# Ordering of the second normalisation's x2n buffer against the row copy on the scalar engine, in a pipelined layernorm, scan and top-2 MoE kernel

A Trainium2 kernel in raw Bass, reviewed for correctness before it was run.

## The reference

~~~python
import numpy as np
import jax
import jax.numpy as jnp
def _softmax(x, axis=-1):
    return jax.nn.softmax(x, axis=axis)
def _gelu(x):
    return jax.nn.gelu(x, approximate=True)
def _silu(x):
    return jax.nn.silu(x)
def _sigmoid(x):
    return jax.nn.sigmoid(x)
def _layernorm(x, axis=-1, eps=1e-05):
    m = jnp.mean(x, axis=axis, keepdims=True)
    v = jnp.var(x, axis=axis, keepdims=True)
    return (x - m) / jnp.sqrt(v + eps)
def _scatter_add(tgt, idx, src, axis=0):
    return tgt.at[idx].add(src)
def _segment_sum(src, seg, n):
    return jax.ops.segment_sum(src, seg, n)
kernel_name = 'mk_seq_preln_d1_jaxref_r4_a699bd'
def setup_inputs(seed: int=0):
    np.random.seed(seed)
    _w = jnp.asarray
    def _L0_attn_setup():
        import jax, jax.numpy as jnp
        import numpy as np
        from jax import lax
        DIM = 256
        B, N = (4, 1024)
        def _rmsnorm(x, gamma):
            scale = jnp.asarray(x.shape[-1], x.dtype) ** 0.5
            norm = jnp.sqrt(jnp.sum(x * x, axis=-1, keepdims=True))
            return x / jnp.maximum(norm, 1e-12) * scale * gamma
        key = jax.random.key(seed)
        k1, k2 = jax.random.split(key)
        x = jax.random.normal(k1, (B, N, DIM), dtype=jnp.float32)
        w_qkva = jax.random.normal(k2, (3 * DIM, DIM), dtype=jnp.float32) * DIM ** (-0.5)
        gamma = jnp.ones((DIM,), dtype=jnp.float32)
        return {'x': x, 'w_qkva': w_qkva, 'gamma': gamma}
    _L0_attn_in = _L0_attn_setup()
    def _L0_ffn_setup():
        import jax, jax.numpy as jnp
        import numpy as np
        B, L, M = (4, 512, 256)
        G, E = (8, 8)
        CAP_FACTOR = 2.0
        def _ffn_size(m, widening=8.0):
            f = int(widening * m) * 2 // 3
            return f + (8 - f) % 8
        H = _ffn_size(M)
        def _gating_top2(logits, C):
            Gd, Sd, Ed = logits.shape
            raw = jax.nn.softmax(logits, axis=-1)
            idx1 = jnp.argmax(raw, axis=-1)
            m1 = jax.nn.one_hot(idx1, Ed, dtype=logits.dtype)
            gate1 = jnp.sum(raw * m1, axis=-1)
            rest = raw * (1.0 - m1)
            idx2 = jnp.argmax(rest, axis=-1)
            m2 = jax.nn.one_hot(idx2, Ed, dtype=logits.dtype)
            gate2 = jnp.sum(rest * m2, axis=-1)
            p1 = jnp.cumsum(m1, axis=-2) - m1
            m1 = m1 * (p1 < C).astype(m1.dtype)
            p1 = jnp.sum(p1 * m1, axis=-1)
            m1_flat = jnp.sum(m1, axis=-1)
            m1_count = jnp.sum(m1, axis=-2)
            p2 = jnp.cumsum(m2, axis=-2) - m2 + m1_count[:, None, :]
            m2 = m2 * (p2 < C).astype(m2.dtype)
            p2 = jnp.sum(p2 * m2, axis=-1)
            m2_flat = jnp.sum(m2, axis=-1)
            gate1 = gate1 * m1_flat
            gate2 = gate2 * m2_flat
            c1 = (gate1[..., None] * jax.nn.one_hot(idx1, Ed, dtype=jnp.float32))[..., None] * jax.nn.one_hot(p1.astype(jnp.int32), C, dtype=jnp.float32)[:, :, None, :]
            c2 = (gate2[..., None] * jax.nn.one_hot(idx2, Ed, dtype=jnp.float32))[..., None] * jax.nn.one_hot(p2.astype(jnp.int32), C, dtype=jnp.float32)[:, :, None, :]
            combine = (c1 + c2).astype(logits.dtype)
            dispatch = (combine != 0).astype(logits.dtype)
            return (dispatch, combine)
        key = jax.random.key(seed)
        k0, k1, k2, k3, k4 = jax.random.split(key, 5)
        return {'inputs': jax.random.normal(k0, (B, L, M), jnp.float32), 'router_w': jax.random.normal(k1, (M, E), jnp.float32) * 0.02, 'w0_kernel': jax.random.normal(k2, (E, M, H), jnp.float32) * 0.02, 'w1_kernel': jax.random.normal(k3, (E, M, H), jnp.float32) * 0.02, 'wo_kernel': jax.random.normal(k4, (E, H, M), jnp.float32) * 0.02}
    _L0_ffn_in = _L0_ffn_setup()
    _d = {'L0_attn_x': _L0_attn_in['x'], 'L0_attn_w_qkva': _L0_attn_in['w_qkva'], 'L0_attn_gamma': _L0_attn_in['gamma'], 'L0_ffn_router_w': _L0_ffn_in['router_w'], 'L0_ffn_w0_kernel': _L0_ffn_in['w0_kernel'], 'L0_ffn_w1_kernel': _L0_ffn_in['w1_kernel'], 'L0_ffn_wo_kernel': _L0_ffn_in['wo_kernel']}
    _x0 = _d['L0_attn_x']
    _d['L0_attn_x'] = jax.random.normal(jax.random.fold_in(jax.random.key(seed), 1), (8, 1024, 256), dtype=_x0.dtype)
    del _x0
    return _d
def reference(L0_attn_x, L0_attn_w_qkva, L0_attn_gamma, L0_ffn_router_w, L0_ffn_w0_kernel, L0_ffn_w1_kernel, L0_ffn_wo_kernel):
    def _L0_attn_ref(x, w_qkva, gamma):
        import jax, jax.numpy as jnp
        import numpy as np
        from jax import lax
        DIM = 256
        B, N = (4, 1024)
        def _rmsnorm(x, gamma):
            scale = jnp.asarray(x.shape[-1], x.dtype) ** 0.5
            norm = jnp.sqrt(jnp.sum(x * x, axis=-1, keepdims=True))
            return x / jnp.maximum(norm, 1e-12) * scale * gamma
        h = _rmsnorm(x, gamma)
        qkva = jnp.einsum('bnd,ed->bne', h, w_qkva)
        q, kv, a = jnp.split(qkva, 3, axis=-1)
        a = jax.nn.sigmoid(a)
        def binary_operator(e_i, e_j):
            a_i, kv_i = e_i
            a_j, kv_j = e_j
            return (a_j * a_i, a_j * kv_i + kv_j)
        _, y = lax.associative_scan(binary_operator, (a, kv), axis=1)
        return q * y
    def _L0_ffn_ref(inputs, router_w, w0_kernel, w1_kernel, wo_kernel):
        import jax, jax.numpy as jnp
        import numpy as np
        B, L, M = (4, 512, 256)
        G, E = (8, 8)
        CAP_FACTOR = 2.0
        def _ffn_size(m, widening=8.0):
            f = int(widening * m) * 2 // 3
            return f + (8 - f) % 8
        H = _ffn_size(M)
        def _gating_top2(logits, C):
            Gd, Sd, Ed = logits.shape
            raw = jax.nn.softmax(logits, axis=-1)
            idx1 = jnp.argmax(raw, axis=-1)
            m1 = jax.nn.one_hot(idx1, Ed, dtype=logits.dtype)
            gate1 = jnp.sum(raw * m1, axis=-1)
            rest = raw * (1.0 - m1)
            idx2 = jnp.argmax(rest, axis=-1)
            m2 = jax.nn.one_hot(idx2, Ed, dtype=logits.dtype)
            gate2 = jnp.sum(rest * m2, axis=-1)
            p1 = jnp.cumsum(m1, axis=-2) - m1
            m1 = m1 * (p1 < C).astype(m1.dtype)
            p1 = jnp.sum(p1 * m1, axis=-1)
            m1_flat = jnp.sum(m1, axis=-1)
            m1_count = jnp.sum(m1, axis=-2)
            p2 = jnp.cumsum(m2, axis=-2) - m2 + m1_count[:, None, :]
            m2 = m2 * (p2 < C).astype(m2.dtype)
            p2 = jnp.sum(p2 * m2, axis=-1)
            m2_flat = jnp.sum(m2, axis=-1)
            gate1 = gate1 * m1_flat
            gate2 = gate2 * m2_flat
            c1 = (gate1[..., None] * jax.nn.one_hot(idx1, Ed, dtype=jnp.float32))[..., None] * jax.nn.one_hot(p1.astype(jnp.int32), C, dtype=jnp.float32)[:, :, None, :]
            c2 = (gate2[..., None] * jax.nn.one_hot(idx2, Ed, dtype=jnp.float32))[..., None] * jax.nn.one_hot(p2.astype(jnp.int32), C, dtype=jnp.float32)[:, :, None, :]
            combine = (c1 + c2).astype(logits.dtype)
            dispatch = (combine != 0).astype(logits.dtype)
            return (dispatch, combine)
        Bb, Ll, Mm = inputs.shape
        S = Bb * Ll // G
        x = inputs.reshape(G, S, Mm)
        logits = jnp.einsum('GSM,ME->GSE', x, router_w)
        cap = int(CAP_FACTOR * S / E)
        C = (cap + 3) // 4 * 4
        dispatch, combine = _gating_top2(logits, C)
        expert_inputs = jnp.einsum('GSEC,GSM->EGCM', dispatch, x)
        layer_w0 = jnp.einsum('EGCM,EMH->EGCH', expert_inputs, w0_kernel)
        layer_w1 = jnp.einsum('EGCM,EMH->EGCH', expert_inputs, w1_kernel)
        hidden = jax.nn.gelu(layer_w0, approximate=True) * layer_w1
        expert_outputs = jnp.einsum('EGCH,EHM->EGCM', hidden, wo_kernel)
        out = jnp.einsum('EGCM,GSEC->GSM', expert_outputs, combine)
        return out.reshape(Bb, Ll, Mm)
    x = L0_attn_x
    x = x + _L0_attn_ref(_layernorm(x, axis=-1), L0_attn_w_qkva, L0_attn_gamma)
    x = x + _L0_ffn_ref(_layernorm(x, axis=-1), L0_ffn_router_w, L0_ffn_w0_kernel, L0_ffn_w1_kernel, L0_ffn_wo_kernel)
    return x
_drawn_inputs = setup_inputs
def setup_inputs(seed=0):
    import zlib
    import numpy as np
    out = dict(_drawn_inputs(seed))
    spreads = {'L0_attn_gamma': (1.0, 0.2)}
    factors = {'L0_ffn_router_w': 8.0,
     'L0_ffn_w0_kernel': 8.0,
     'L0_ffn_w1_kernel': 8.0,
     'L0_ffn_wo_kernel': 8.0}
    for name, (base, spread) in spreads.items():
        noise = np.random.default_rng([zlib.crc32(name.encode()), seed]).standard_normal(out[name].shape)
        drawn = base * np.exp(spread * noise) if base else spread * noise
        out[name] = jnp.asarray(drawn.astype(out[name].dtype))
    for name, factor in factors.items():
        out[name] = (out[name] * factor).astype(out[name].dtype)
    return out
~~~

## The kernel before

This version failed with a data race:

~~~text
RaceCondition: Single-core race (core 0)
WRITE(x2n) without proper synchronization with prior op READ(x2n) which is Activation instruction #230, but this WRITE is only synchronized with Activation instructions through #229.
Prior Instruction I-1337 : ACT Activation wait:S[norm2]>=14 out=[dt.float32@rows_set:[[2080, 128], [260, 8], [1, 256]]] in=[dt.float32@x2n_set:[[2048, 128], [1, 2048]], 0, 1, 0] func=ActivationFunctionType.Copy  update:S[rows_x]++1
Current Instruction I-1340 : ACT Activation wait:S[t2]>=13 out=[dt.float32@x2n_set:[[2048, 128], [1, 256]]] in=[dt.float32@xring_set+2048:[[6176, 128], [1, 256]], dt.float32@nb2_set:[[8, 128], [1, 1]], dt.float32@sc2_set:[[8, 128], [1, 1]], 0] func=ActivationFunctionType.Identity 
~~~

Parts that the change does not touch are left out, as marked.

~~~python
from contextlib import ExitStack
import numpy as np
import concourse.bass as bass
from concourse import mybir
F32 = mybir.dt.float32
F32R = mybir.dt.float32r
BF16 = mybir.dt.bfloat16
I32 = mybir.dt.int32
ALU = mybir.AluOpType
ACT = mybir.ActivationFunctionType
AXX = mybir.AxisListType.X
P = 128
PREPARE = 6
LN_EPS = 1e-5
NORM_MIN = 1e-12
FREE_SCATTER = 1
FREE_MUL = 2
FREE_DOWN = 3
FREE_ROWS = 2
class Turn:
    def __init__(self, value, least=None):
        self.value = value
# ... lines 23 to 45 left out
def build(nc, x_in, w_qkva, gamma_in, router_in, w0_in, w1_in, wo_in, out):
    G, S, D = x_in.shape
    E, _, H = w0_in.shape
    CAP = (2 * S // E + 3) // 4 * 4
    KD = D // P
    TILES = S // P
    HT = TILES // 2
    T = HT * P
    NCH = 3 * D // P
    HC = -(-H // P)
    HLAST = H - (HC - 1) * P
    ROW = D + 4
    GT1, GT2, EX1, TOK = D, D + 1, D + 2, D + 3
    ESLOTS = G * CAP
    NSLOT = E * ESLOTS
    FT = ESLOTS // T
    FJ = T // P
    NTOK = G * S
    WCOL = 2 * KD * P + D
    STAGES = 4
    XSLOTS = 3
    XG = TILES * D
    assert (G, KD, TILES, FT, T, FJ) == (8, 2, 8, 4, 512, 4) and E * 16 <= P
    slots = nc.dram_tensor("slots", [NSLOT + 2 * S, ROW], F32, kind="Internal").ap()
    sums = nc.dram_tensor("sums", [NTOK + T, D], F32, kind="Internal").ap()
    with ExitStack() as ctx:
        def sb(name, shape, dt=F32):
            return ctx.enter_context(nc.sbuf_tensor(name, shape, dt))
        def sem(name):
            return ctx.enter_context(nc.semaphore(name))
# ... lines 76 to 143 left out
        bank = [ctx.enter_context(nc.psum_tensor(f"bank{i}", [P, 512], F32)) for i in range(8)]
# ... lines 145 to 188 left out
        norm2 = sem("norm2")
        rows_x = sem("rows_x")
        x1_stored = [sem(f"x1_stored{h}") for h in range(2)]
        t2 = sem("t2")
# ... lines 193 to 250 left out
                sync.dma_start(dst, src).then_inc(w_staged[s], 16)
            sync.dma_start(stage[0:n, s, 2 * KD * P:WCOL],
                           wo_in[bass.ds(ev, 1), c, :].rearrange("o h m -> h (o m)")).then_inc(w_staged[s], 16)
        per_stage = [len(range(s, HC, STAGES)) for s in range(STAGES)]
        def staged(eng, e, hc):
            s = hc % STAGES
            wait(eng, w_staged[s], e, 48 * per_stage[s], 48 * (hc // STAGES + 1))
        def chunk_before(hc):
            return hc - STAGES if hc >= STAGES else max(c for c in range(HC) if c % STAGES == hc) - HC
        @block.sync
        def _(sync):
            def wait_apart(signal, turn, per, more):
                wait(sync, signal, turn, per, more)
                if not turn.fixed:
                    stand_apart(sync)
            def ring_half(g, h):
                at = (g.value % XSLOTS) * XG + h * HT * D
                return xring[:, bass.ds(at, HT * D)].rearrange("p (j c) -> p j c", j=HT)
            def load_x(g, h):
                if not g.fixed or g.value >= XSLOTS:
                    wait_apart(x1_stored[h], g, 16, -16 * (XSLOTS - 1))
                    wait_apart(norm2, g, 2, -2 * XSLOTS + h + 1)
                wait_apart(x_loaded[h], g, 16, 0)
                sync.dma_start(
                    ring_half(g, h),
                    x_in[bass.ds(g.value, 1), h * T:(h + 1) * T, :].rearrange("o (j p) c -> p (o j) c", p=P),
                ).then_inc(x_loaded[h], 16)
            def store_x1(g, h):
                wait_apart(x1_done, g, 2, h + 1)
                wait_apart(x1_stored[h], g, 16, 0)
                sync.dma_start(
                    sums[0:NTOK, :].rearrange("(g t) c -> g t c", g=G)[bass.ds(g.value, 1), h * T:(h + 1) * T, :]
                    .rearrange("o (j p) c -> p (o j) c", p=P),
                    ring_half(g, h),
                ).then_inc(x1_stored[h], 16)
            load_x(Turn(0), 0)
            sync.dma_start(wraw, w_qkva.rearrange("(c p) d -> p c d", p=P)).then_inc(wq_loaded, 16)
            sync.dma_start(gamma[:, :], gamma_in.rearrange("(k p) -> p k", p=P),
                           allow_slow_non_contiguous=True).then_inc(consts_loaded, 16)
            sync.dma_start(router[:, :, :], router_in.rearrange("(k p) e -> p k e", p=P)).then_inc(consts_loaded, 16)
            load_x(Turn(0), 1)
            load_x(Turn(1), 0)
            load_x(Turn(1), 1)
            for hc in range(STAGES):
                weight_loads(sync, Turn(0), hc)
            sync.wait_ge(fill_made, 1)
            sync.dma_start(sums[NTOK:NTOK + T, :].rearrange("(p j) c -> p j c", p=P),
                           fill[:, :, 0:D]).then_inc(sums_tail, 16)
            for n in range(E * FT):
                sync.dma_start(slots[n * T:(n + 1) * T, :].rearrange("(p j) c -> p j c", p=P),
                               fill[:, :, :]).then_inc(prefilled, 16)
                if n == FT:
                    load_x(Turn(2), 0)
                    load_x(Turn(2), 1)
            def step(i):
                for h in range(2):
                    if not i.fixed or i.value < G + 1:
                        store_x1(i.plus(-1), h)
                    if not i.fixed or i.value + 2 < G:
                        load_x(i.plus(2), h)
            step(Turn(1))
            for hc in range(STAGES, HC):
                sync.wait_ge(w_split0, chunk_before(hc) + 1)
                weight_loads(sync, Turn(0), hc)
            with sync.Fori(2, G - 2) as i:
                step(Turn(i, 2))
            for i in range(G - 2, G + 1):
                step(Turn(i))
            def load_rows(e, t):
                wait_apart(rows_free, e, FT, t + 1)
                sync.wait_ge(scatter_done, 2 * (t + 1) + FREE_SCATTER)
                src = slots[0:NSLOT, :].rearrange("(e s) c -> e s c", e=E)[bass.ds(e.value, 1), t * T:(t + 1) * T, :]
                sync.dma_start(rows2[:, t % 2], src.rearrange("o (p j) c -> p (o j) c", p=P)).then_inc(
                    rows_loaded[t % 2], 16)
            last_there = G - 1 - (G - 1 - 2) % XSLOTS
            for h in range(2):
                sync.wait_ge(x1_stored[h], 16 * (last_there + 1))
            sync.wait_ge(norm2, 2 * (last_there + 1))
            load_rows(Turn(0), 0)
            sync.wait_ge(w_split0, HC)
            def expert(e, last):
                for t in range(FT):
                    if t < FT - 1:
                        load_rows(e, t + 1)
                    elif not last:
                        load_rows(e.plus(1), 0)
                        for hc in range(HC):
                            wait_apart(w_split, e, HC, HC + chunk_before(hc) + 1)
                            weight_loads(sync, e.plus(1), hc)
                    if last:
                        wait_apart(rows_free, e, FT, t + 1 + FREE_ROWS)
                        a, b = t * NTOK // FT, (t + 1) * NTOK // FT
                        sync.dma_start(out.rearrange("g s c -> (g s) c")[a:b, :].rearrange("(p j) c -> p (j c)", p=P),
                                       sums[a:b, :].rearrange("(p j) c -> p (j c)", p=P)).then_inc(out_stored, 16)
            experts(sync, expert)
            sync.wait_ge(out_stored, 16 * FT)
        @block.gpsimd
        def _(pool):
            pool.sem_inc(scatter_done, FREE_SCATTER)
            pool.sem_inc(rows_free, FREE_ROWS)
            pool.memset(ident[:, :], 0.0).then_inc(consts_raw, 1)
            pool.memset(before[:, :], 1.0).then_inc(consts_raw, 1)
            pool.wait_ge(consts_raw, 2)
            pool.affine_select(out=ident[:, :], in_=ident[:, :], compare_op=ALU.not_equal, fill=1.0, base=0,
                               pattern=[[-1, P]], channel_multiplier=1)
            pool.affine_select(out=before[:, :], in_=before[:, :], compare_op=ALU.is_gt, fill=0.0, base=0,
                               pattern=[[1, P]], channel_multiplier=-1)
            pool.memset(nhalf[:, :], -0.5)
            pool.memset(phalf[:, :], 0.5)
            pool.memset(ones[:, :], 1.0)
            pool.memset(fill[:, :, 0:TOK], 0.0)
            pool.iota(fill[:, :, TOK].bitcast(I32), pattern=[[1, FJ]], base=NTOK,
                      channel_multiplier=FJ).then_inc(fill_made, 1)
            pool.iota(rank[:, :], pattern=[[-1, E]], base=E, channel_multiplier=0,
                      allow_small_or_imprecise_dtypes=True)
            pool.iota(dump[:, :], pattern=[[P, 2 * TILES]], base=NSLOT, channel_multiplier=1,
                      allow_small_or_imprecise_dtypes=True)
            pool.iota(tokid[:, :], pattern=[[P, TILES]], base=0, channel_multiplier=1,
                      allow_small_or_imprecise_dtypes=True)
            pool.memset(slotbase[:, :], float(E * ESLOTS))
            pool.memset(expert_no[:, :], 0.0).then_inc(consts_made, 1)
            def first_weights(a, b):
                for hc in range(a, b):
                    staged(pool, Turn(0), hc)
                    pool.tensor_copy(whi[:, hc, :], stage[:, hc % STAGES, :]).then_inc(w_hi0, 1)
                    pool.wait_ge(w_hi0, hc + 1)
                    pool.tensor_tensor(wlo[:, hc, :], stage[:, hc % STAGES, :], whi[:, hc, :].bitcast(F32),
                                       ALU.subtract).then_inc(w_split0, 1)
            def powers1(g, h):
                wait(pool, stats1, g, 2, h + 1)
                pool.tensor_tensor(pw1[:, h, 0, :], ve1[:, h, 0, :], nhalf[:, :], ALU.pow)
                pool.tensor_tensor(pw1[:, h, 1, :], ve1[:, h, 1, :], phalf[:, :], ALU.pow).then_inc(pow1, 1)
            def powers2(g, h):
                wait(pool, stats2, g, 2, h + 1)
                pool.tensor_tensor(sc2[:, h, :], ve2[:, h, :], nhalf[:, :], ALU.pow).then_inc(pow2, 1)
            def scatter(g, k, a, b):
                if k == 0 and a == 0:
                    pool.wait_ge(prefilled, 16 * E * FT)
                    wait(pool, routed, g, 1, 1)
                    wait(pool, rows_x, g, 1, 1)
                for t in range(a, b):
                    pool.indirect_dma_start(slots[:, :], bass.IndirectOffsetOnAxis(sloti[:, k, t:t + 1], 0),
                                            rows[:, t, :], None).then_inc(scattered, 16)
                if k == 1 and b == TILES:
                    wait(pool, scattered, g, 16 * 2 * TILES, 16 * 2 * TILES)
                    pool.sem_inc(scatter_done, 1)
            def step(i):
                A, C, Dg = live(i, 1), live(i, -1), live(i, -2)
                if A:
                    powers1(i.plus(1), 0)
                if C:
                    powers2(i.plus(-1), 0)
                if Dg:
                    scatter(i.plus(-2), 0, 0, TILES // 2)
                if C:
                    powers2(i.plus(-1), 1)
                if Dg:
                    scatter(i.plus(-2), 0, TILES // 2, TILES)
                if A:
                    powers1(i.plus(1), 1)
                if Dg:
                    scatter(i.plus(-2), 1, 0, TILES)
                if i.fixed and i.value in (0, 1):
                    first_weights(*((0, STAGES) if i.value == 0 else (STAGES, HC)))
            pipeline(pool, step)
            pool.wait_ge(sums_tail, 16)
            for h in range(2):
                pool.wait_ge(x1_stored[h], 16 * G)
            def expert(e, last):
                for t in range(FT):
                    wait(pool, y_read, e, FT * FJ, FJ * (t + 1) + FJ)
                    stand_apart(pool)
                    for j in range(FJ):
                        idx = rows2[:, t % 2, j, TOK:TOK + 1].bitcast(I32)
                        pool.indirect_dma_start(sums[:, :], bass.IndirectOffsetOnAxis(idx, 0),
                                                ysb[:, t % 2, j, :], None, compute_op=ALU.add).then_inc(added, 16)
                    wait(pool, added, e, 16 * FJ * FT, 16 * FJ * (t + 1))
                    pool.sem_inc(rows_free, 1)
            experts(pool, expert)
        @block.scalar
        def _(act):
            act.sem_inc(y_read, FJ)
            act.wait_ge(consts_loaded, 32)
            def sigmoid(g, h, ch):
                wait(act, a_done, g, 4, 2 * h + ch + 1)
                act.activation(sig[:, ch, :], pa[:, :], ACT.Sigmoid).then_inc(sig_done, 1)
            def normalise1(g, h):
                wait(act, fac1, g, 2, h + 1)
                wait(act, t1, g, 2, h)
                for j in range(HT):
                    last = act.activation(xn[:, j, :], xslot(g, h, j), ACT.Identity,
                                          bias=nb1[:, h, j:j + 1], scale=sc1[:, h, j:j + 1])
                last.then_inc(norm1, 1)
            def split1(g, h):
                wait(act, t1, g, 2, h + 1)
                for k in range(KD):
                    act.activation(xThi[:, h, k, :], tA[k][:, :], ACT.Copy, scale=gamma[:, k:k + 1]).then_inc(split_hi, 1)
            def normalise2(g, h):
                wait(act, fac2, g, 2, h + 1)
                wait(act, t2, g, 2, h - 1)
                for j in range(HT):
                    last = act.activation(x2n[:, h, j, :], xslot(g, h, j), ACT.Identity,
                                          bias=nb2[:, h, j:j + 1], scale=sc2[:, h, j:j + 1])
                last.then_inc(norm2, 1)
            def copy_rows(g):
                wait(act, scatter_done, g, 1, FREE_SCATTER)
                wait(act, norm2, g, 2, 2)
                act.activation(rows[:, :, 0:D], x2n[:, :, :, :].rearrange("p h j c -> p (h j) c"),
                               ACT.Copy).then_inc(rows_x, 1)
            def read_t2(g, h):
                wait(act, t2, g, 2, h + 1)
                wait(act, logits, g, 2, h)
                for k in range(KD):
                    act.activation(x2nT[:, k, :], tC[k][:, :], ACT.Copy).then_inc(x2nT_done, 1)
            def exponent(g):
                wait(act, shifted, g, 1, 1)
                act.activation(ex[:, :, :], dl[:, :, :], ACT.Exp).then_inc(exps, 1)
            act.wait_ge(wq_t, 1)
            for k in range(KD):
                for a, b in ((0, 512), (512, NCH * P)):
                    act.activation(wThi[:, k, a:b], bank[2 * k + a // 512][:, 0:b - a], ACT.Copy).then_inc(wq_hi, 1)
            def step(i):
                A, B, C, Dg = live(i, 1), live(i, 0), live(i, -1), live(i, -2)
                if Dg:
                    copy_rows(i.plus(-2))
                if B:
                    sigmoid(i, 0, 0)
                if A:
                    normalise1(i.plus(1), 0)
                if B:
                    sigmoid(i, 0, 1)
                if C:
                    normalise2(i.plus(-1), 0)
                if A:
                    split1(i.plus(1), 0)
                if B:
                    sigmoid(i, 1, 0)
                if C:
                    normalise2(i.plus(-1), 1)
                    read_t2(i.plus(-1), 0)
                if A:
                    normalise1(i.plus(1), 1)
                if B:
                    sigmoid(i, 1, 1)
                if A:
                    split1(i.plus(1), 1)
                if C:
                    read_t2(i.plus(-1), 1)
                    exponent(i.plus(-1))
            pipeline(act, step)
            def prepare(e, t):
                for k in range(KD):
                    wait(act, ft, e, KD * FT, KD * t + k + 1)
                    act.activation(xThi[:, t % 2, k, :], tA[k][:, :], ACT.Copy).then_inc(fx_hi, 1)
            prepare(Turn(0), 0)
            for h in range(2):
                act.wait_ge(x1_stored[h], 16 * G)
            def next_weights(e, hc):
                staged(act, e.plus(1), hc)
                wait(act, down, e, HC * FT, HC * (FT - 1) + hc + 1 + FREE_DOWN)
                act.activation(whi[:, hc, :], stage[:, hc % STAGES, :], ACT.Copy).then_inc(w_hi, 1)
            def expert(e, last):
                for t in range(FT):
                    fetch = t == FT - 1 and not last
                    for hc in range(HC):
                        n = P if hc < HC - 1 else HLAST
                        c = HC * t + hc
                        wait(act, up0, e, HC * FT, c + 1)
                        act.activation(gel[0:n, hc % 2, :], up[hc % 2][0][0:n, :],
                                       ACT.Gelu_apprx_tanh).then_inc(gelu_done, 1)
                        wait(act, mul_done, e, HC * FT, c + 1 + FREE_MUL)
                        user = c - 3 if hc >= 3 else c - hc - HC + max(q for q in range(HC) if q % 3 == hc)
                        wait(act, down, e, HC * FT, user + 1 + FREE_DOWN)
                        act.activation(hhi[0:n, hc % 3, :], hf[0:n, hc % 2, :], ACT.Copy).then_inc(h_hi, 1)
                        if hc == PREPARE and (t < FT - 1 or not last):
                            prepare(*(e, t + 1) if t < FT - 1 else (e.plus(1), 0))
                        if fetch and hc >= 3:
                            next_weights(e, hc - 3)
                    wait(act, down, e, HC * FT, HC * (t + 1) + FREE_DOWN)
                    wait(act, gate_done, e, FT, t + 1)
                    wait(act, rows_free, e, FT, t + 1)
                    for j in range(FJ):
                        act.activation(ysb[:, t % 2, j, :], yb[j // 2][:, (j % 2) * D:(j % 2 + 1) * D], ACT.Copy,
                                       scale=gslot[:, t % 2, j:j + 1]).then_inc(y_read, 1)
                    if fetch:
                        for hc in range(HC - 3, HC):
                            next_weights(e, hc)
            experts(act, expert)
        @block.vector
        def _(dve):
            dve.sem_inc(w_split, HC)
            dve.sem_inc(mul_done, FREE_MUL)
            dve.wait_ge(consts_loaded, 32)
            dve.wait_ge(consts_made, 1)
            in_stats1 = Chain(dve, stats_chain1, 4)
            in_fac1 = Chain(dve, fac_chain1, 8)
            in_stats2 = Chain(dve, stats_chain2, 4)
            in_choose = Chain(dve, choose_chain, 14)
            in_place = Chain(dve, place_chain, 9)
            in_gate = Chain(dve, gate_chain, FT + 1)
            def statistics1(g, h):
                wait(dve, x_loaded[h], g, 16, 16)
                stand_apart(dve)
                in_stats1.begin(g, 2 * h)
                for j in range(HT):
                    last = dve.bn_stats(st1[:, h, j, :], xslot(g, h, j))
                in_stats1.link(last)
                stand_apart(dve)
                for j in range(HT):
                    last = dve.bn_aggr(mv1[:, h, j, :], st1[:, h, j, :])
                in_stats1.link(last)
                dve.tensor_scalar(ve1[:, h, 0, :], mv1[:, h, :, 1], LN_EPS, None, ALU.add)
                dve.tensor_scalar(ve1[:, h, 1, :], mv1[:, h, :, 1], float(D), None, ALU.mult).then_inc(stats1, 1)
            def factors1(g, h):
                wait(dve, pow1, g, 2, h + 1)
                in_fac1.begin(g, 4 * h)
                in_fac1.link(dve.tensor_tensor(nrm[:, :], pw1[:, h, 0, :], pw1[:, h, 1, :], ALU.mult))
                in_fac1.link(dve.tensor_scalar(rec[:, :], nrm[:, :], NORM_MIN, None, ALU.max))
                in_fac1.link(dve.reciprocal(rec[:, :], rec[:, :]))
                in_fac1.link(dve.scalar_tensor_tensor(out=sc1[:, h, :], in0=pw1[:, h, 0, :], scalar=float(D) ** 0.5,
                                                      in1=rec[:, :], op0=ALU.mult, op1=ALU.mult))
                dve.scalar_tensor_tensor(out=nb1[:, h, :], in0=mv1[:, h, :, 0], scalar=-1.0, in1=sc1[:, h, :],
                                         op0=ALU.mult, op1=ALU.mult).then_inc(fac1, 1)
            def split1(g, h):
                for k in range(KD):
                    wait(dve, split_hi, g, 4, 2 * h + k + 1)
                    dve.scalar_tensor_tensor(out=xTlo[:, h, k, :], in0=tA[k][:, :], scalar=gamma[:, k:k + 1],
                                             in1=xThi[:, h, k, :].bitcast(F32), op0=ALU.mult,
                                             op1=ALU.subtract).then_inc(split_lo, 1)
            def recurrence(g, h, ch):
                n = 2 * h + ch + 1
                wait(dve, sig_done, g, 4, n)
                wait(dve, kv_done, g, 4, n)
                dve.tensor_tensor_scan(y[:, h, ch, :], sig[:, ch, :], pkv[:, :],
                                       0.0 if h == 0 else y[:, 0, ch, T - 1:T], ALU.mult, ALU.add).then_inc(scan_done, 1)
                wait(dve, scan_done, g, 4, n)
                wait(dve, q_done, g, 4, n)
                wait(dve, back, g, 2, h - 1)
                dve.tensor_tensor(z[:, h, ch, :], pq[:, :], y[:, h, ch, :], ALU.mult).then_inc(z_done, 1)
            def residual(g, h):
                wait(dve, back, g, 2, h + 1)
                for m in range(HT // 2):
                    at = xslot(g, h, 2 * m, 2)
                    last = dve.tensor_tensor(at, at, tC[m][:, :], ALU.add)
                last.then_inc(x1_done, 1)
                wait(dve, x1_done, g, 2, h + 1)
                stand_apart(dve)
                in_stats2.begin(g, 2 * h)
                for j in range(HT):
                    last = dve.bn_stats(st2[:, h, j, :], xslot(g, h, j))
                in_stats2.link(last)
                stand_apart(dve)
                for j in range(HT):
                    last = dve.bn_aggr(mv2[:, h, j, :], st2[:, h, j, :])
                in_stats2.link(last)
                dve.tensor_scalar(ve2[:, h, :], mv2[:, h, :, 1], LN_EPS, None, ALU.add).then_inc(stats2, 1)
            def factors2(g, h):
                wait(dve, pow2, g, 2, h + 1)
                dve.scalar_tensor_tensor(out=nb2[:, h, :], in0=mv2[:, h, :, 0], scalar=-1.0, in1=sc2[:, h, :],
                                         op0=ALU.mult, op1=ALU.mult).then_inc(fac2, 1)
            def over_experts(ap):
                return ap.unsqueeze(2).to_broadcast([P, TILES, E])
            lg3 = lg.rearrange("p (t e) -> p t e", e=E)
            cum4 = cum.rearrange("p (k t e) -> p k t e", k=2, e=E)
            ranks = rank[:, :].unsqueeze(1).to_broadcast([P, TILES, E])
            def choose(g):
                wait(dve, logits, g, 2, 2)
                in_choose.begin(g)
                link = in_choose.link
                link(dve.reduce_max(mx[:, :], lg3, AXX))
                dve.tensor_tensor(dl[:, :, :], lg3, over_experts(mx[:, :]), ALU.subtract).then_inc(shifted, 1)
                wait(dve, exps, g, 1, 1)
                link(dve.reduce_sum(sm[:, :], ex[:, :, :], AXX))
                link(dve.reciprocal(rs[:, :], sm[:, :]))
                link(dve.tensor_tensor(raw[:, :, :], ex[:, :, :], over_experts(rs[:, :]), ALU.mult))
                for k in range(2):
                    p = raw if k == 0 else ex
                    link(dve.reduce_max(gate[:, k, :], p[:, :, :], AXX))
                    link(dve.tensor_tensor(eq[:, :, :], p[:, :, :], over_experts(gate[:, k, :]), ALU.is_equal))
                    link(dve.tensor_tensor(dl[:, :, :], eq[:, :, :], ranks, ALU.mult))
                    link(dve.reduce_max(top[:, k, :], dl[:, :, :], AXX))
                    ins = dve.tensor_tensor(mask[:, k, :, :], dl[:, :, :], over_experts(top[:, k, :]), ALU.is_equal)
                    if k == 0:
                        link(ins)
                        link(dve.scalar_tensor_tensor(
                            out=ex[:, :, :].rearrange("p t e -> p (t e)"),
                            in0=mask[:, 0, :, :].rearrange("p t e -> p (t e)"), scalar=0.0,
                            in1=raw[:, :, :].rearrange("p t e -> p (t e)"), op0=ALU.is_equal, op1=ALU.mult))
                    else:
                        ins.then_inc(masks, 1)
                in_choose.end()
            def place(g):
                wait(dve, counted, g, 1, 1)
                in_place.begin(g)
                link = in_place.link
                link(dve.tensor_scalar(cnt1[:, :], tot, float(CAP), None, ALU.min))
                dve.tensor_tensor(pos[:, 0, :, :], cum4[:, 0], mask[:, 0, :, :], ALU.mult)
                link(dve.tensor_tensor(pos[:, 1, :, :], cum4[:, 1],
                                       cnt1[:, :].unsqueeze(1).to_broadcast([P, TILES, E]), ALU.add))
                link(dve.tensor_tensor(pos[:, 1, :, :], pos[:, 1, :, :], mask[:, 1, :, :], ALU.mult))
                link(dve.reduce_sum(psel[:, :, :].rearrange("p k t -> p (k t)"),
# ... lines 652 to 754 left out
        def _(pe):
# ... lines 756 to 758 left out
            PARTS = ((0, 0), (0, 1), (1, 0))
# ... lines 760 to 909 left out
_INS = ["L0_attn_x", "L0_attn_w_qkva", "L0_attn_gamma", "L0_ffn_router_w", "L0_ffn_w0_kernel", "L0_ffn_w1_kernel",
        "L0_ffn_wo_kernel"]
def kernel(**inputs):
# ... lines 913 to 918 left out
    for name in _INS:
        a = _np.ascontiguousarray(inputs[name])
        arrays[f"in_{name}"] = a
        args.append(nc.dram_tensor(f"in_{name}", a.shape, _mybir.dt.from_np(a.dtype), kind="ExternalInput").ap())
    out = nc.dram_tensor("out_0", arrays["in_L0_attn_x"].shape, F32, kind="ExternalOutput").ap()
# ... lines 924 to 927 left out
~~~

## The change

`x2n` holds one group's second-layernorm output. `copy_rows` moves it into `rows` for the scatter one pipeline step later, and the next group's `normalise2` then overwrites it. The change makes `normalise2` wait on `rows_x`, the semaphore that `copy_rows` raises, before it writes either half of `x2n`. The scalar engine then orders the overwrite after its own earlier read, also in the draining steps where no other work lies between the two.

~~~diff
--- before.py
+++ after.py
@@ -447,8 +447,9 @@
                     act.activation(xThi[:, h, k, :], tA[k][:, :], ACT.Copy, scale=gamma[:, k:k + 1]).then_inc(split_hi, 1)
             def normalise2(g, h):
                 wait(act, fac2, g, 2, h + 1)
                 wait(act, t2, g, 2, h - 1)
+                wait(act, rows_x, g, 1, 0)
                 for j in range(HT):
                     last = act.activation(x2n[:, h, j, :], xslot(g, h, j), ACT.Identity,
                                           bias=nb2[:, h, j:j + 1], scale=sc2[:, h, j:j + 1])
                 last.then_inc(norm2, 1)
~~~

## The check

The check is the build for the chip, then a run in the instruction-level simulator with its race detector on. The run must end, and the outputs must be finite and agree with the reference within bounds. The ways it can end:

A. it passes
B. a data race: two accesses to the same memory (SBUF, PSUM or DRAM) that nothing orders, a PSUM bank conflict among them
C. a semaphore race: a wait that different increments can meet, or an increment or clear that is not ordered with a wait and can change what the wait sees
D. deadlock or hang: instructions wait on each other for ever, whether the build finds the cycle, the simulator stops, or the run times out
E. NaN or inf turns up in an output or on the way
F. wrong values: finite, but they differ from the reference by more than the check allows
G. a read of memory that was never written or still holds another tile's data, or an access out of bounds
H. the build refuses the kernel: no space, an operand or instruction that the hardware rules do not allow, or a check of the builder such as low-precision accumulation
I. the chip stops the program with an error

## The review, before the run

**The reported race.** In ACT step i, `copy_rows(i.plus(-2))` reads all of `x2n`, and later `normalise2(i.plus(-1), h)` writes one half. Both run on ACT. The Trainium skill's PSUM page describes the ScalarE queue as strict FIFO, but the detector still wants a completed signal between the read and the overwrite.

The failing pair was `copy_rows(6)` (`norm2>=14`) and `normalise2(7, 0)` (`t2>=13`), both in step 8. Earlier steps have `sigmoid(i, 0, 0)` between the two. A path through `sig_done`, DVE and `fac2` probably gave the order there. In step 8, `live(i, 0)` and `live(i, 1)` are false, so nothing did.

**The new count.** `wait(act, rows_x, g, 1, 0)` asks for `rows_x >= g`. `copy_rows` adds one per group, so g is reached exactly when groups 0..g-1 are copied.
- g=0 asks for 0. `normalise1` already passes such a value with `wait(act, t1, g, 2, h)`.
- g=1 falls in step 2, the first loop trip, after `copy_rows(0)`.
- g=7 falls in step 8 and asks for 7, which is the increment of `copy_rows(6)`, instruction #230 in the report.
- h=1 repeats the same satisfied wait.

**Deadlock.** The increment waited for is issued earlier in the same ACT step, since `copy_rows` comes first. For g >= 1, group g-1 is live at offset -2. `copy_rows(g-1)` needs `scatter_done >= g` with one credit, so scatters 0..g-2, which Pool issued a step earlier. It also needs `norm2 >= 2g`, from the previous step. No cycle appears.

**Semaphore race.** Only ACT increments `rows_x`. When the wait runs, at most g increments have been issued, so no later increment can satisfy it. Pool's `wait(pool, rows_x, g, 1, 1)` is unaffected.

**Other hazards on x2n.** The PE transposes of the old half are covered by `t2 >= 2g + h - 1`. The write-after-write goes through `norm2`, PE and `t2`. `copy_rows(7)` in step 9 waits for `norm2 >= 16`, and no `normalise2` follows.

**Drain of the neighbours.**
- `rows`: `copy_rows(g)` waits for `scatter_done >= g+1`, so scatter g-1 has landed.
- `sc2` and `nb2` for (7, 0): their writes precede the old failing instruction through `pow2` and `fac2`, so they ran before the report.
- `x2nT`: guarded by `logits >= 2g + h`.
- `ex`: guarded by `shifted`, which follows the earlier `choose` on DVE.

**Expert phase, visible lines.** H=1368, HC=11, CAP=256, so each 512-slot tile holds two groups.
- `load_rows` asks for `2 * (t + 1) + FREE_SCATTER`, which matches.
- `gel`: HC is odd, so chunk 10 and the next chunk 0 share a buffer. ACT has already waited for the multiply of the preceding chunk, so this is safe.
- `ysb` and `rows2`: the `rows_free` credit of 2 releases tile n-2.
- `y_read`: the FJ credit matches Pool's `FJ * (t + 1) + FJ`.
- PE's up-projection work needs `fx_hi`, issued after `copy_rows(7)` on ACT, so users of old phase-one buffers on that path are ordered.
- Slots are prefilled, fill rows carry distinct tail tokens, and each `added` total is awaited before the next tile, so the accumulating scatters do not overlap on a row.

**Values.** The change adds no arithmetic and no storage. Hi/lo splits and routing are untouched.

**Least trusted place.** The earlier run stopped in step 8, so the rest of the drain and the expert phase are unproven in this version. The end of `place` and most of PE are not shown. In step 9, `place(7)` overwrites `sloti` and the tail columns of `rows` after `scatter(6)`. Without `sigmoid` in that step, it needs its own `scatter_done` wait. The FREE_SCATTER credit suggests that wait exists, but the line is not visible.

Chances: A 0.70, B 0.16, C 0.03, D 0.03, E 0.01, F 0.04, G 0.01, H 0.01, I 0.01.

Forecast: A

## The result

The version passed the check.

## Why

**What the earlier run decides.** The report names a read of all of `x2n` that raises `rows_x` and waits for `norm2>=14`. In `copy_rows` the wait is `wait(act, norm2, g, 2, 2)`, so 2g + 2 = 14 and g = 6. The later write waits for `t2>=13`. In `normalise2` the wait is `wait(act, t2, g, 2, h - 1)`, so with h = 0, 2g - 1 = 13 and g = 7. Both belong to step 8, where offset -2 is group 6 and offset -1 is group 7. The overwrite was ordered only through Activation instruction #229, and the read is #230.

**What now orders the pair.** The new line is `wait(act, rows_x, g, 1, 0)`. For g = 7 it asks for 7. `copy_rows` adds one per group through `.then_inc(rows_x, 1)`, so the seventh increment is the one made by `copy_rows(6)`. The overwrite now waits on the completion of exactly the read that the detector named. The h = 1 half asks for the same value and comes later on the same engine.

**Why it does not hang.** On ACT, `copy_rows(i.plus(-2))` stands first in `step`, and `normalise2(i.plus(-1), 0)` stands after it. The waiter therefore comes after the holder in code order. The holder needs `norm2` counts raised by ACT in the step before and `scatter_done` counts for groups below its own. Group 0 asks for 0, which is met from the start.

**Why the count cannot be met early.** In the lines shown, only `copy_rows` raises `rows_x`. When `normalise2` of group g waits, ACT has issued g increments at most, so g can only mean groups 0 to g-1. Pool's `wait(pool, rows_x, g, 1, 1)` asks for one more, after the copy of its own group, and is unchanged.

**The other readers of `x2n`.** The tensor engine's code is left out, but the waits in `read_t2` and `normalise2` indicate that its transposes of each half are counted by `t2`. Half h of group g-1 brings it to 2(g-1) + h + 1 = 2g + h - 1, which is the value waited for.

**Slips that would have broken it (not run).**
- A last argument of 1 would ask for `copy_rows(g)`. In code order `normalise2(g, 0)` is the waiter and `copy_rows(g)` comes a step later. That copy needs `norm2` at 2g + 2, which this `normalise2` has yet to raise. ACT would stop at group 0.
- A wait for 6 at group 7 would be one too low. `copy_rows(5)` meets that, so such a wait would not cover the reported read.
- Guarding only h = 1 would leave the reported write, which starts at the first column of `x2n`, as it was.
- Placing `copy_rows` after `normalise2` in the step would make each wait from group 1 on depend on a later ACT instruction.

**What is not settled.** The earlier run got past the same pair for groups before 7, so some other path ordered it there. The evidence does not show which path. The detector did not ask for the new wait in those steps. In the earlier run ACT had not reached the rest of the drain or the expert phase. This run reached them and passed, without saying which waits carried them.

## On a chip

Nothing shown ran on a chip, so real timing stays open. The new wait itself rests on an increment attached to the copy instruction, and the Trainium skill's PSUM page says that such increments fire when the instruction completes.

## The review in hindsight

The review was right. The step that decided it was tying the added wait to the reported pair by number: "g=7 falls in step 8 and asks for 7, which is the increment of `copy_rows(6)`, instruction #230 in the report." It then placed holder before waiter in the ACT step, "since `copy_rows` comes first", which closed the deadlock that an extra wait can bring.

One statement about the earlier steps stayed a guess, and the review marked it so: "A path through `sig_done`, DVE and `fac2` probably gave the order there." The pass neither confirms nor refutes it. The forecast does not depend on it, because the new wait covers every group.

Its least trusted place, `place(7)` overwriting `sloti` in the drain, produced no race in this run.

## What to carry to other kernels

When a pipelined kernel overwrites a buffer that an earlier instruction of the same engine reads, give the overwrite a wait on a completion signal of that read. In-order issue did not satisfy the race detector here. Check the draining steps separately, because the first reported race came in a step where the work between read and overwrite had fallen away. For an added wait on an increment of the same engine, compute its value for the first and last groups and confirm that the matching increment stands earlier in code order.
